# A change to a kernel

A Trainium2 kernel in Tile. Each change is traced through the code before it is run; then its result is given, and at the end why.

## The inputs

From the reference program:

~~~python
kernel_name = 'mk_conv_attn_hybrid_d4_conv_nhwc96_1f976d'
~~~

The reference program's inputs, by name, type and shape:

~~~text
x: float32 [4, 64, 64, 96]
L0_conv_in_proj_w: float32 [384, 96]
L0_conv_conv_w: float32 [192, 1, 3, 3]
L0_conv_conv_b: float32 [192]
L0_conv_x_proj_weight: float32 [4, 38, 192]
L0_conv_dt_projs_weight: float32 [4, 192, 6]
L0_conv_dt_projs_bias: float32 [4, 192]
L0_conv_A_logs: float32 [768, 16]
L0_conv_Ds: float32 [768]
L0_conv_out_norm_w: float32 [192]
L0_conv_out_norm_b: float32 [192]
L0_conv_out_proj_w: float32 [96, 192]
L1_conv_in_proj_w: float32 [768, 192]
L1_conv_conv_w: float32 [384, 1, 3, 3]
L1_conv_conv_b: float32 [384]
L1_conv_x_proj_w: float32 [4, 44, 384]
L1_conv_dt_w: float32 [4, 384, 12]
L1_conv_dt_b: float32 [4, 384]
L1_conv_A_logs: float32 [1536, 16]
L1_conv_Ds: float32 [1536]
L1_conv_out_norm_w: float32 [384]
L1_conv_out_norm_b: float32 [384]
L1_conv_out_proj_w: float32 [192, 384]
L2_attn_Wqkv: float32 [96, 288]
L2_attn_bqkv: float32 [288]
L2_attn_Wff: float32 [96, 96]
L2_attn_bff: float32 [96]
L2_ffn_W1: float32 [384, 96]
L2_ffn_b1: float32 [384]
L2_ffn_W2: float32 [96, 384]
L2_ffn_b2: float32 [96]
L3_attn_Wqkv: float32 [96, 288]
L3_attn_bqkv: float32 [288]
L3_attn_Wff: float32 [96, 96]
L3_attn_bff: float32 [96]
L3_ffn_W1: float32 [384, 96]
L3_ffn_b1: float32 [384]
L3_ffn_W2: float32 [96, 384]
L3_ffn_b2: float32 [96]
~~~

## The kernel

This version passes the check below. Parts that the changes do not touch are left out, as marked.

~~~python
from contextlib import ExitStack
import concourse.bass as bass
import concourse.tile as tile
from concourse import mybir
F32 = mybir.dt.float32
F16 = mybir.dt.float16
F8 = mybir.dt.float8e5
AF = mybir.ActivationFunctionType
ALU = mybir.AluOpType
AX = mybir.AxisListType
PSUM = bass.MemoryType.PSUM
DRAM = bass.MemoryType.DRAM
ET = mybir.EngineType
IN_ORDER = {ET.PE, ET.DVE, ET.Activation, ET.Pool}
NB, HH, WW, CH = 4, 64, 64, 96
LTOK = HH * WW
WF = WW // 2 + 1
NST = 16
C, P = 3, 128
SM = 512
LATE, BURST = "late", "burst"
RATES = [1.75, 2.3, 2.47, 2.47, 2.47, 2.47]
EXP_LN = "natural_log_exp_and_others"
class Cfg:
    def __init__(self, pre, NI, KI, NR, nat, R, parts, rows, segs, eps):
        self.pre = pre
        self.NI, self.PI, self.KI = NI, P // NI, KI
        self.DI = C * self.PI
        self.NR, self.L, self.nat = NR, NR * 64, nat
        self.R, self.M = R, R + 2 * NST
        self.parts = parts
        self.rows = [(sum(rows[:i]), n) for i, n in enumerate(rows)]
        self.segs = [(sum(segs[:i]), n) for i, n in enumerate(segs)]
        self.eps = eps
CFG0 = Cfg("l0", 2, 1, HH, 0, 6, [(0, 32), (32, 64)], [8] * 8, [512] * 8, 1e-5)
CFG1 = Cfg("l1", 1, 2, WF, 1, 12, [(0, WF)], [8, 8, 6, 6, 5], [512, 512, 384, 384, 320], 1e-5)
def spread(flat, n, inner):
    return flat.rearrange("p (r i) -> p i r", i=inner)
class Env:
    def __init__(self, tc, psum, wide=1):
        self.tc, self.nc, self.psum, self.wide = tc, tc.nc, psum, wide
        self.later, self.queue, self.done = [], [], {None}
        self.key = self.task = self.wants = None
    def defer(self, fn):
        self.later.append(fn)
    def pool(self, name):
        return self.tc.tile_pool(name=name, bufs=1, reuse_waits="tile")
    def add(self, key, task):
        self.queue.append((key, task))
    def flush(self):
        later, self.later = self.later, []
        for fn in later:
            fn()
# ... lines 54 to 69 left out
    def require(self, key):
        while key not in self.done:
            self.step(self.wants)
    def finish(self):
        while self.task is not None or self.queue:
            self.step(self.wants)
def together(tasks, width):
    tasks, active = list(tasks), []
    while tasks or active:
        while tasks and len(active) < width:
            active.append(tasks.pop(0))
        for task in list(active):
            try:
                yield next(task)
            except StopIteration:
                active.remove(task)
class Block:
    def __init__(self, tc, pool, cfg, w, ident, dram):
        self.tc, self.nc, self.cfg, self.dram, self.w = tc, tc.nc, cfg, dram, w
        self.ident = ident
        nc = tc.nc
        def load(name, shape, src=None):
            t = pool.tile(list(shape), F32, name=f"{cfg.pre}_{name}", tag=f"{cfg.pre}{name}")
            nc.sync.dma_start(out=t, in_=w[name] if src is None else src)
            return t
        self.xpw = load("xpw", (P, C, 4, cfg.NI * cfg.M))
        self.dtw = load("dtw", (cfg.NI * cfg.M, 4, C * P))
        self.dtb = load("dtb", (P, C, 4))
        self.conv_b = load("conv_b", (P, C))
        self.lnw = load("lnw", (P, C))
        self.lnb = load("lnb", (P, C))
        self.mean_w = load("mean_w", (P, P))
        self.A = load("alog", (P, C, 4, NST))
        nc.scalar.activation(self.A, self.A, AF.Exp)
        nc.vector.tensor_scalar(self.A, self.A, -1.0, None, ALU.mult)
        self.eps = pool.tile([P, 1], F32, name=cfg.pre + "_eps", tag=cfg.pre + "eps")
        nc.vector.memset(self.eps, cfg.eps)
        self.skip = pool.tile([P, C, P], F32, name=cfg.pre + "_skip", tag=cfg.pre + "skip")
        self.diag = dram.tile([P, C, 9, P], F32, name=cfg.pre + "_diagd", tag=cfg.pre + "diagd")
        with tc.tile_pool(name=cfg.pre + "ini", bufs=1) as ip:
            ds = ip.tile([P, C, 4], F32, name=cfg.pre + "_ds", tag="ds")
            nc.sync.dma_start(out=ds, in_=w["ds"])
            dsum = ip.tile([P, C], F32, name=cfg.pre + "_dsum", tag="dsum")
            nc.vector.tensor_reduce(dsum, ds, AX.X, ALU.add)
            convw = self.convw = pool.tile([P, C, 9], F32, name=cfg.pre + "_convw", tag=cfg.pre + "convw")
            nc.sync.dma_start(out=convw, in_=w["conv_w"])
            for c in range(C):
                nc.vector.tensor_scalar(self.skip[:, c, :], ident, dsum[:, c : c + 1], None, ALU.mult)
                diag = ip.tile([P, 9, P], F32, name=f"{cfg.pre}_diag{c}", tag="diag", bufs=2)
                for t in range(9):
                    nc.vector.tensor_scalar(diag[:, t, :], ident, convw[:, c, t : t + 1], None, ALU.mult)
                nc.sync.dma_start(out=self.diag[:, c], in_=diag)
    def dram_tile(self, name, shape, g, bufs=NB):
        pre = self.cfg.pre
        return self.dram.tile(list(shape), F32, name=f"{pre}_{name}_{g}", tag=f"{pre}{name}", bufs=bufs)
    def in_proj(self, out, wi, half, xin, n):
        cfg = self.cfg
        for i in range(cfg.NI):
            for ki in range(cfg.KI):
                if i or ki:
                    yield
                self.nc.tensor.matmul(
                    out[i * cfg.PI : (i + 1) * cfg.PI, :n],
                    wi[:, ki, half, :],
                    xin[:, max(i, ki), :n],
                    start=(ki == 0),
                    stop=(ki == cfg.KI - 1),
                )
    def visits(self, E, sp, wi, xf, blocks, half, nm, w, done):
        def load(r, n):
            x = sp.tile([CH, 2, 512], F32, name=f"xi{half}_{nm}_{r}", tag=f"xin{w}", bufs=2)
            self.nc.sync.dma_start(out=x[:, :, : n * 64], in_=xf[:, :, r * 64 : (r + n) * 64])
            return x
        nxt = load(*blocks[0])
        yield
        yield
        for b, (r, n) in enumerate(blocks):
            x, nxt = nxt, load(*blocks[b + 1]) if b + 1 < len(blocks) else None
            pi = E.psum(f"pi{half}_{nm}_{r}")
            yield from self.in_proj(pi, wi, half, x, n * 64)
            E.defer(lambda r=r, n=n, pi=pi: done(r, n, pi))
            yield
    def in_weights(self, sp, g, c, w):
        cfg = self.cfg
        wi = sp.tile([CH, cfg.KI, 2, cfg.PI], F32, name=f"{cfg.pre}_wi_{g}_{c}", tag=f"wi{w}", bufs=2)
        self.nc.sync.dma_start(out=wi, in_=self.w["inw"][:, :, :, c, :])
        return wi
    def project(self, E, g, io):
        nc, cfg = self.nc, self.cfg
        NR, xf, W = cfg.NR, io["xf"], min(E.wide, C)
        io["u"] = u = [self.dram_tile(f"u{j}", (P, C, cfg.L), g) for j in range(2)]
        PR = max(b - a for a, b in cfg.parts)
        def chunk(sp, c, w):
            vector = W > 1 and c > 0
            if not vector:
                diag = sp.tile([P, 9, P], F32, name=f"{cfg.pre}_dg_{g}_{c}", tag="diag")
                nc.sync.dma_start(out=diag, in_=self.diag[:, c])
            wi = self.in_weights(sp, g, c, w)
            for p0, p1 in cfg.parts:
                nm, pr = f"{cfg.pre}_{g}_{c}_{p0}", p1 - p0
                pad = sp.tile([P, PR + 2, 66], F32, name=f"pad_{nm}", tag=f"pad{w}")
                nc.gpsimd.memset(pad[:, : pr + 2, 0:1], 0.0)
                nc.gpsimd.memset(pad[:, : pr + 2, 65:66], 0.0)
                if p0 == 0:
                    nc.gpsimd.memset(pad[:, 0, :], 0.0)
                if p1 == NR:
                    nc.gpsimd.memset(pad[:, pr + 1, :], 0.0)
                def to_pad(r, n, pi):
                    nc.scalar.copy(
                        pad[:, r - p0 + 1 : r - p0 + 1 + n, 1:65],
                        pi[:, : n * 64].rearrange("p (r w) -> p r w", w=64),
                    )
                lo, hi = max(p0 - 1, 0), min(p1 + 1, NR)
                blocks = [(r, min(8, hi - r)) for r in range(lo, hi, 8)]
                if blocks[-1][1] < 4 and len(blocks) > 1:
                    cut = hi - lo
                    k = len(blocks)
                    sizes = [cut // k + (i < cut % k) for i in range(k)]
                    blocks = [(lo + sum(sizes[:i]), s) for i, s in enumerate(sizes)]
                yield from self.visits(E, sp, wi, xf, blocks, 0, nm, w, to_pad)
                uh = sp.tile([P, PR * 64], F32, name=f"uh_{nm}", tag=f"h{w}", bufs=2)
                def to_u(r, n, pc):
                    nc.scalar.activation(
                        uh[:, (r - p0) * 64 : (r - p0 + n) * 64], pc[:, : n * 64], AF.Identity,
                        bias=self.conv_b[:, c : c + 1],
                    )
                for t in range(9 if vector else 0):
                    dy, dx = divmod(t, 3)
                    o = uh[:, : pr * 64].rearrange("p (r w) -> p r w", w=64)
                    v = pad[:, dy : dy + pr, dx : dx + 64]
                    k = self.convw[:, c, t : t + 1]
                    if t == 0:
                        yield
                        nc.vector.tensor_scalar(o, v, k, self.conv_b[:, c : c + 1], ALU.mult, ALU.add)
                    else:
                        nc.vector.scalar_tensor_tensor(o, v, k, o, ALU.mult, ALU.add)
                    yield
                for r, n in cfg.rows:
                    if vector or not p0 <= r < p1:
                        continue
# ... lines 210 to 229 left out
                if W == 1:
                    yield from self.flip_part(sp, g, c, p0, p1, uh, u[1 - cfg.nat])
        with E.pool(f"{cfg.pre}pj{g}") as sp:
            yield from together([chunk(sp, c, c % W) for c in range(C)], W)
            if W > 1:
                nc.scalar.preload_act_table_set(EXP_LN)
    def flip_part(self, sp, g, c, p0, p1, uh, out):
        nc, cfg = self.nc, self.cfg
        pr, PR = p1 - p0, max(b - a for a, b in cfg.parts)
        ut = sp.tile([P, 64, PR], F32, name=f"ut_{cfg.pre}_{g}_{c}_{p0}", tag="h0", bufs=2)
        for w in range(0, 64, 8):
            yield LATE
            nc.gpsimd.tensor_copy(
                ut[:, w : w + 8, :pr],
                uh[:, : pr * 64].rearrange("p (r w) -> p w r", w=64)[:, w : w + 8, :],
            )
        nc.sync.dma_start(
            out=out[:, c, :].rearrange("p (w r) -> p w r", r=cfg.NR)[:, :, p0:p1], in_=ut[:, :, :pr]
        )
    def flip(self, E, g, io):
        cfg = self.cfg
        PR = max(b - a for a, b in cfg.parts)
        with E.pool(f"{cfg.pre}fl{g}") as sp:
            for c in range(C):
                for p0, p1 in cfg.parts:
                    uh = sp.tile([P, PR * 64], F32, name=f"fl_{cfg.pre}_{g}_{c}_{p0}", tag="h0", bufs=2)
                    n = (p1 - p0) * 64
                    self.nc.sync.dma_start(out=uh[:, :n], in_=io["u"][cfg.nat][:, c, p0 * 64 : p1 * 64])
                    yield
                    yield
                    yield from self.flip_part(sp, g, c, p0, p1, uh, io["u"][1 - cfg.nat])
        yield
    def gate(self, E, g, io):
        nc, cfg = self.nc, self.cfg
        io["gz"] = gz = self.dram_tile("gz", (P, C, cfg.L), g)
        PR = max(b - a for a, b in cfg.parts)
        with E.pool(f"{cfg.pre}gt{g}") as sp:
            for c in range(C):
                wi = self.in_weights(sp, g, c, 0)
                for p0, p1 in cfg.parts:
                    nm, pr = f"{cfg.pre}_{g}_{c}_{p0}", p1 - p0
                    zh = sp.tile([P, PR * 64], F32, name=f"zh_{nm}", tag="h0", bufs=2)
                    def to_z(r, n, pz):
                        nc.scalar.copy(zh[:, (r - p0) * 64 : (r - p0 + n) * 64], pz[:, : n * 64])
                    blocks = [(r, n) for r, n in cfg.rows if p0 <= r < p1]
                    yield from self.visits(E, sp, wi, io["xf"], blocks, 1, nm, 0, to_z)
                    yield BURST
                    nc.scalar.activation(zh[:, : pr * 64], zh[:, : pr * 64], AF.Silu)
# ... lines 278 to 280 left out
    def gated(self, E, g, io, out_proj):
        nc, cfg = self.nc, self.cfg
        yn, yo = io["y"][cfg.nat], io["y"][1 - cfg.nat].rearrange("k (w r) c -> r w k c", r=cfg.NR)
        u, gz = io["u"][cfg.nat], io["gz"]
        with E.pool(f"{cfg.pre}nm{g}") as sp:
            wo = sp.tile([P, C, self.w["wo"].shape[2]], F32, name=f"{cfg.pre}_wo_{g}", tag="wo")
            nc.sync.dma_start(out=wo, in_=self.w["wo"])
            tiles = [
                (b, i, r + i, min(2, n - i)) for b, (r, n) in enumerate(cfg.rows) for i in range(0, n, 2)
            ]
            def load(b, i, r, n):
                nm = f"{cfg.pre}_{g}_{r}"
                yt = sp.tile([P, 2, 2, C * P], F32, name=f"yt_{nm}", tag="yt", bufs=2)
                nc.sync.dma_start(
                    out=yt[: n * 64, 0], in_=yn[:, r * 64 : (r + n) * 64, :].rearrange("k t c -> t k c")
                )
                for m in range(n):
                    nc.sync.dma_start(out=yt[m * 64 : (m + 1) * 64, 1], in_=yo[r + m])
                ut = sp.tile([P, C, P], F32, name=f"ut_{nm}", tag="ut", bufs=2)
                nc.sync.dma_start(out=ut[:, :, : n * 64], in_=u[:, :, r * 64 : (r + n) * 64])
                return yt, ut
            todo = iter(tiles)
            nxt = load(*next(todo))
            yield
            yield
            yield
            for b, (r, nr) in enumerate(cfg.rows):
                n = nr * 64
                nm = f"{cfg.pre}_{g}_{r}"
                z = sp.tile([P, C, 512], F32, name=f"zb_{nm}", tag="zb")
                nc.sync.dma_start(out=z[:, :, :n], in_=gz[:, :, r * 64 : r * 64 + n])
                y = sp.tile([P, C, 512], F32, name=f"yb_{nm}", tag="yb")
                for i in range(0, nr, 2):
                    m = min(2, nr - i) * 64
                    yt, ut = nxt
                    more = next(todo, None)
                    nxt = load(*more) if more else None
                    ps = E.psum(f"py_{nm}_{i}")[:, : C * P].rearrange("p (c t) -> p c t", c=C)
                    for c in range(C):
# ... lines 320 to 323 left out
                    for c in range(C):
                        for k in range(4):
                            nc.tensor.matmul(
# ... lines 327 to 329 left out
                                start=False,
                                stop=(c == C - 1 and k == 3),
                                is_transpose=True,
                            )
# ... lines 334 to 344 left out
                sq = sp.tile([P, C, 512], F32, name=f"sq_{nm}", tag="sq")
# ... lines 346 to 351 left out
                ln = sp.tile([P, 512], F32, name=f"ln_{nm}", tag="ln")
                nc.scalar.activation(ln[:, :n], pv[:, :n], AF.Ln, bias=self.eps)
                nc.scalar.activation(pv[:, :n], ln[:, :n], AF.Exp, scale=-0.5)
                yield
                for c in range(C):
                    nc.vector.scalar_tensor_tensor(
                        y[:, c, :n], y[:, c, :n], self.lnw[:, c : c + 1], pv[:, :n], ALU.mult, ALU.mult
                    )
                yield LATE
                for c in range(C):
                    nc.vector.scalar_tensor_tensor(
                        y[:, c, :n], y[:, c, :n], self.lnb[:, c : c + 1], z[:, c, :n], ALU.add, ALU.mult
                    )
                yield
                yield from out_proj(E, sp, wo, y, r, nr)
class Phase:
    def __init__(self, blk, g, io, needs, side, rate):
        self.blk, self.g, self.io, self.needs, self.side, self.rate = blk, g, io, needs, side, rate
class Seg:
    def __init__(self, ph, k, a, S, first, last):
        self.ph, self.blk, self.cfg = ph, ph.blk, ph.blk.cfg
        self.k, self.a, self.S, self.first, self.last = k, a, S, first, last
        self.rev = k >= 2
        self.nm = f"{self.cfg.pre}_{ph.g}_{k}_{a}"
        self.blocks = [(t, min(P, S - t)) for t in range(0, S, P)]
        full = S // P
        self.runs = [(0, full, P)] + ([(full, full + 1, S % P)] if S % P else [])
        self.bx, self.b, self.c, self.u, self.after = {}, {}, {}, None, None
class Step:
    def __init__(self, z, q, c):
        self.z, self.q, self.c = z, q, c
        self.nm = f"{z.nm}_{q}_{c}"
def scans(tc, ctx, phases, ident):
    nc = tc.nc
    NBK = SM // P
    NQ = NST // 4
    sp = ctx.enter_context(tc.tile_pool(name="scan", bufs=1))
    ps = ctx.enter_context(tc.tile_pool(name="scanps", bufs=1, space=PSUM))
    E = Env(tc, lambda name: ps.tile([P, 512], F32, name=name, tag="ms"))
    segs = []
    for ph in phases:
        for k in (0, 2, 1, 3):
            order = ph.blk.cfg.segs[::-1] if k >= 2 else ph.blk.cfg.segs
            segs += [Seg(ph, k, a, S, i == 0, i == len(order) - 1) for i, (a, S) in enumerate(order)]
    for z, after in zip(segs, segs[1:]):
        z.after = after
    def load_u(z):
        z.u = sp.tile([P, C, SM], F32, name=f"us_{z.nm}", tag="us")
        nc.sync.dma_start(out=z.u[:, :, : z.S], in_=z.ph.io["u"][z.k % 2][:, :, z.a : z.a + z.S])
    def prepare(z):
        blk, cfg, k, S, nm = z.blk, z.cfg, z.k, z.S, z.nm
        rows = cfg.NI * cfg.M
        def room():
            return ps.tile([P, 512], F32, name=f"pp_{nm}", tag="pp")
        z.xd = blk.dram_tile("xd", (rows, SM), nm, bufs=4)
        if z.u is None:
            load_u(z)
            yield
            yield
            yield
        u = z.u
        px = room()
        for c in range(C):
            nc.tensor.matmul(px[:rows, :S], blk.xpw[:, c, k, :], u[:, c, :S], start=(c == 0), stop=(c == C - 1))
            yield
        yield
        xs = sp.tile([P, SM], F32, name=f"xs_{nm}", tag="xs", bufs=2)
        nc.scalar.copy(xs[:rows, :S], px[:rows, :S])
        nc.sync.dma_start(out=z.xd[:, :S], in_=xs[:rows, :S])
        yield
        z.delta = sp.tile([P, C, SM], F32, name=f"delta_{nm}", tag="delta", bufs=2)
        for c in range(C):
            pd = room()
            nc.tensor.matmul(pd[:, :S], blk.dtw[:, k, c * P : (c + 1) * P], xs[:rows, :S], start=True, stop=True)
            yield
            yield
# ... lines 428 to 434 left out
        pb = room()
        pbv = pb[:, : NBK * rows].rearrange("p (b m) -> p b m", b=NBK)
        for i, (t, n) in enumerate(z.blocks):
            nc.tensor.transpose(pbv[:n, i, :], xs[:rows, t : t + n], ident[:rows, :rows])
        z.bt = sp.tile([P, NBK, rows], F32, name=f"bt_{nm}", tag=f"bt{cfg.pre}", bufs=2)
        yield
# ... lines 441 to 446 left out
        z.du = sp.tile([P, C, SM], F32, name=f"du_{nm}", tag="du", bufs=2)
        nc.vector.tensor_tensor(z.du[:, :, :S], z.delta[:, :, :S], u[:, :, :S], ALU.mult)
        if z.after and z.after.ph.needs[z.after.k % 2] in E.done:
            load_u(z.after)
        yield
        z.dut = sp.tile([P, NBK, C, P], F32, name=f"dut_{nm}", tag="dut", bufs=2)
        for c in range(C):
            pt = room().rearrange("p (b d) -> p b d", b=NBK)
            for i, (t, n) in enumerate(z.blocks):
                nc.tensor.transpose(pt[:n, i, :], z.du[:, c, t : t + n], ident)
            yield
            for lo, hi, n in z.runs:
                nc.scalar.copy(z.dut[:n, lo:hi, c], pt[:n, lo:hi, :])
    def broadcast(z, n, what):
        cfg, S = z.cfg, z.S
        NI, PI = cfg.NI, cfg.PI
        t = sp.tile([P, 2, SM], F32, name=f"bc{what}_{z.nm}_{n}", tag=f"bc{what}", bufs=2 + 2 * what)
        for i in range(NI):
            r = i * cfg.M + cfg.R + what * NST + n
            nc.sync.dma_start(
                out=t[i * PI : (i + 1) * PI, :, :S],
                in_=z.xd[r : r + 2, :S].rearrange("(o n) l -> o n l", o=1).to_broadcast([PI, 2, S]),
            )
        return t
    def fetch(z, q):
        z.c[q] = [broadcast(z, 4 * q + 2 * j, 1) for j in range(2)]
        z.b[q] = broadcast(z, 4 * q + 2, 0)
    def make_bx(z, q):
        NI, PI, M, R = z.cfg.NI, z.cfg.PI, z.cfg.M, z.cfg.R
        for j in range(2):
            t = sp.tile([P, NBK, C, P], F32, name=f"bx_{z.nm}_{q}_{j}", tag="bx", bufs=4)
            z.bx[q, j] = t
            for b, (_, n) in enumerate(z.blocks):
                for i in range(NI):
                    m = i * M + R + 4 * q + j
                    ch = slice(i * PI, (i + 1) * PI)
                    nc.scalar.activation(
                        t[:n, b, :, ch], z.dut[:n, b, :, ch], AF.Copy, scale=z.bt[:n, b, m : m + 1]
                    )
                    yield
    def take(gen, n):
        for _ in range(n):
            next(gen, None)
    def drain(gen):
        for _ in gen:
            pass
    def room(st, j):
        return ps.tile([P, 512], F32, name=f"ab_{st.nm}_{j}", tag="ab", bufs=3)
    def transposed(st, j):
        pb = room(st, j)
        for b, (t, n) in enumerate(st.z.blocks):
            nc.tensor.transpose(pb[:, t : t + n], st.z.bx[st.q, j][:n, b, st.c], ident[:n, :n])
        return pb
    def exp(out, st, n):
        z = st.z
        nc.scalar.activation(
            out, z.delta[:, st.c, : z.S], AF.Exp, scale=z.blk.A[:, st.c, z.k, n : n + 1]
        )
    def front_x(st):
        st.ax = sp.tile([P, 2, SM], F32, name=f"ax_{st.nm}", tag="ax", bufs=2)
        for j in range(2):
            exp(st.ax[:, j, : st.z.S], st, 4 * st.q + j)
    def front_y(st, j):
        st.ay[j] = room(st, 2 + j)
        exp(st.ay[j][:, : st.z.S], st, 4 * st.q + 2 + j)
    def front_b(st):
        S = st.z.S
        st.hy = sp.tile([P, 2, SM], F32, name=f"hy_{st.nm}", tag="hy")
        for j in range(2):
            nc.gpsimd.tensor_tensor(
                st.hy[:, j, :S], st.z.du[:, st.c, :S], st.z.b[st.q][:, j, :S], ALU.mult
            )
    def scan(st, h, j, a, b, n):
        z = st.z
        step = -1 if z.rev else 1
        nc.vector.tensor_tensor_scan(
            h[:, j, : z.S][:, ::step],
            a[:, : z.S][:, ::step],
            b[:, : z.S][:, ::step],
            0.0 if z.first else z.state[st.c][:, n : n + 1],
            ALU.mult,
            ALU.add,
        )
    def keep_state(copy, st, h, n0):
        z = st.z
        if not z.last:
            e = 0 if z.rev else z.S - 1
            copy(
                z.state[st.c][:, n0 : n0 + 2].rearrange("p (j o) -> p j o", o=1), h[:, :, e : e + 1]
            )
    def accumulate(st, hc, n0):
        z = st.z
        for j in range(2):
            blocks = list(enumerate(z.blocks))
            for b, (t, n) in blocks[:: 1 - 2 * j]:
                nc.tensor.matmul(
                    z.acc[st.c][:n, b, :],
                    hc[:, j, t : t + n],
                    ident,
                    start=(n0 + j == 0 and b == 0),
                    stop=(n0 + j == NST - 1 and b == 0),
                    is_transpose=True,
                )
    def open_segment(z, before):
        if z.first:
            z.state = [
                sp.tile([P, NST], F32, name=f"state_{z.nm}_{c}", tag=f"state{c}", bufs=2) for c in range(C)
            ]
        else:
            z.state = before.state
        z.acc = [
            ps.tile([P, 512], F32, name=f"acc_{z.nm}_{c}", tag=f"acc{c}").rearrange("p (b d) -> p b d", b=NBK)
            for c in range(C)
        ]
    def close_chunk(st):
        z, c = st.z, st.c
        y = sp.tile([P, NBK, P], F32, name=f"y_{st.nm}", tag="y", bufs=2)
        for lo, hi, n in z.runs:
            nc.scalar.copy(y[:n, lo:hi], z.acc[c][:n, lo:hi])
            t = z.a + lo * P
            nc.sync.dma_start(
                out=z.ph.io["y"][z.k % 2][z.k // 2, t : t + (hi - lo) * n, c * P : (c + 1) * P].rearrange(
                    "(b p) d -> p b d", p=n
                ),
                in_=y[:n, lo:hi],
            )
    steps = [Step(z, q, c) for z in segs for q in range(NQ) for c in range(C)]
    none = iter(())
    with tc.manual_schedule(engines=IN_ORDER):
        drain(prepare(segs[0]))
        drain(make_bx(segs[0], 0))
        fetch(segs[0], 0)
        st = steps[0]
        st.px, st.ay = [transposed(st, j) for j in range(2)], {}
        front_x(st)
        front_b(st)
        front_y(st, 0)
        closing = None
        bgen, pgen, pwants, at, due = make_bx(segs[0], 1), none, None, 0, 0.0
        def prepare_more(kind):
            nonlocal pwants
            if pwants not in (None, kind):
                return False
            pwants = next(pgen, LATE)
            return True
        def slot(kind, hold=False):
            nonlocal due
            if hold:
                E.flush()
                return
            prepare_more(kind)
            due = min(due + st.z.ph.rate / 3, 3.0)
            if due >= 1.0:
                due -= E.step(kind)
        def burst():
            if BURST in (pwants, E.wants):
                E.flush()
            if pwants is BURST:
                return prepare_more(BURST)
            if E.wants is BURST:
                E.step(BURST)
                return True
            return False
        for i, st in enumerate(steps):
            z, q, c, S = st.z, st.q, st.c, st.z.S
            nxt = steps[i + 1] if i + 1 < len(steps) else None
            if q == 0 and c == 0:
                after = z.after
                if at == 0 or z.ph is not segs[at - 1].ph:
                    if closing:
                        close_chunk(closing)
                        closing = None
                    z.ph.io["y"] = [z.blk.dram_tile(f"y{j}", (2, z.cfg.L, C * P), z.ph.g) for j in range(2)]
                    for fn, arg in z.ph.side:
                        E.add((fn, arg), fn(E, arg))
                open_segment(z, segs[at - 1] if at else None)
                if after:
                    E.require(after.ph.needs[after.k % 2])
                pgen, pwants = prepare(after) if after else none, None
                at += 1
            if c == 0:
                if q + 1 < NQ:
                    fetch(z, q + 1)
                elif after:
                    drain(pgen)
                    bgen = make_bx(after, 0)
                    fetch(after, 0)
            per = -(-2 * z.cfg.NI * NBK // C)
            hx = sp.tile([P, 2, SM], F32, name=f"hx_{st.nm}", tag="hx")
            scan(st, hx, 0, st.ax[:, 0], st.px[0], 4 * q)
            front_y(st, 1)
            if nxt:
                nxt.ay = {}
                front_x(nxt)
            long = burst()
            scan(st, hx, 1, st.ax[:, 1], st.px[1], 4 * q + 1)
            slot(None)
            if nxt:
                if c == C - 1:
                    drain(bgen)
                    if q + 2 < NQ:
                        bgen = make_bx(z, q + 2)
                    elif q + 1 == NQ:
                        bgen = make_bx(nxt.z, 1)
                nxt.px = [transposed(nxt, 0)]
            hcx = sp.tile([P, 2, SM], F32, name=f"hcx_{st.nm}", tag="hcx", bufs=2)
            nc.gpsimd.tensor_tensor(hcx[:, :, :S], hx[:, :, :S], z.c[q][0][:, :, :S], ALU.mult)
            keep_state(nc.gpsimd.tensor_copy, st, hx, 4 * q)
            first = 0 if long else per - per // 2
            take(bgen, first)
            scan(st, st.hy, 0, st.ay[0], st.hy[:, 0], 4 * q + 2)
            if nxt:
                nxt.px.append(transposed(nxt, 1))
            slot(None, hold=long)
            scan(st, st.hy, 1, st.ay[1], st.hy[:, 1], 4 * q + 3)
            keep_state(nc.gpsimd.tensor_copy if long else nc.scalar.copy, st, st.hy, 4 * q + 2)
            if nxt:
                front_y(nxt, 0)
            take(bgen, per - first)
            if closing:
                close_chunk(closing)
            accumulate(st, hcx, 4 * q)
            slot(LATE)
            hcy = sp.tile([P, 2, SM], F32, name=f"hcy_{st.nm}", tag="hcy", bufs=2)
            nc.vector.tensor_tensor(hcy[:, :, :S], st.hy[:, :, :S], z.c[q][1][:, :, :S], ALU.mult)
            if nxt:
                front_b(nxt)
            accumulate(st, hcy, 4 * q + 2)
            closing = st if q == NQ - 1 else None
        close_chunk(closing)
        E.finish()
def normalized(E, ins, grp, eps, g, images, out, dram):
    nc = E.nc
    xn = dram.tile([CH, len(images), LTOK], F32, name=f"xn_{g}", tag="xn", bufs=NB)
    out["xf"] = xn
    bufs = 3 if E.wide == 1 else 16
    with E.pool(f"gn{g}") as sp:
        kept = {}
        def load(b, q):
            if E.wide > 1 and (b, q) in kept:
                return kept[b, q]
            x = sp.tile([CH, 512], F32, name=f"gx{int((b, q) in kept)}_{b}_{q}", tag="gx", bufs=bufs)
            nc.sync.dma_start(out=x, in_=ins["xT"][b, :, q * 512 : (q + 1) * 512])
            kept[b, q] = x
            return x
# ... lines 692 to 696 left out
        for i, b in enumerate(images):
            st = sp.tile([CH, 8, 6], F32, name=f"gst_{b}", tag="gst", bufs=2)
# ... lines 699 to 702 left out
            mv = sp.tile([CH, 2], F32, name=f"gmv_{b}", tag="gmv", bufs=2)
# ... lines 704 to 708 left out
            gm = sp.tile([CH, 2], F32, name=f"gm_{b}", tag="gm", bufs=2)
            nc.vector.tensor_copy(gm[:, 0:1], pg[:CH, 0:1])
            dv = sp.tile([CH, 1], F32, name=f"gdv_{b}", tag="gdv", bufs=2)
            nc.vector.tensor_tensor(dv, mv[:, 0:1], gm[:, 0:1], ALU.subtract)
            nc.vector.scalar_tensor_tensor(dv, dv, dv, mv[:, 1:2], ALU.mult, ALU.add)
            yield
            pv = E.psum(f"pgv_{b}")
            nc.tensor.matmul(pv[:CH, 0:1], grp, dv, start=True, stop=True)
            yield
            nc.scalar.activation(gm[:, 1:2], pv[:CH, 0:1], AF.Ln, bias=eps[:CH])
            nc.scalar.activation(gm[:, 1:2], gm[:, 1:2], AF.Exp, scale=-0.5)
            yield
            for q in range(8):
                x = load(b, q)
                yield LATE
                nc.vector.tensor_scalar(x, x, gm[:, 0:1], gm[:, 1:2], ALU.subtract, ALU.mult)
                nc.sync.dma_start(out=xn[:, i, q * 512 : (q + 1) * 512], in_=x)
        yield
def out0(images, ins, x0):
    def task(E, blk, sp, wo, y, r, nr):
        nc = E.nc
        PI = blk.cfg.PI
        tok = slice(r * 64, (r + nr) * 64)
        for i, b in enumerate(images):
            xr = sp.tile([P, 4, CH], F32, name=f"xr_{b}_{r}", tag="xr", bufs=2)
            nc.sync.dma_start(out=xr, in_=ins["x"][b, tok, :].rearrange("(t p) c -> p t c", p=P))
            po = E.psum(f"po_{b}_{r}")[:, : 4 * CH].rearrange("p (t c) -> p t c", t=4)
            half = slice(i * PI, (i + 1) * PI)
            for m in range(4):
                for c in range(C):
# ... lines 739 to 750 left out
def out1(att, b):
    def task(E, blk, sp, wo, y, r, nr):
        nc = E.nc
        a = sp.tile([HH, 8, 2 * CH], F32, name=f"ab_{b}_{r}", tag="ab")
        for i0 in range(0, nr, 2):
            m = min(2, nr - i0)
            po = E.psum(f"po1_{b}_{r}_{i0}")[:HH, : 4 * CH].rearrange("p (k c) -> p k c", k=2)
            for i in range(m):
                if i:
                    yield
                for c in range(C):
                    nc.tensor.matmul(
                        po[:, i, :],
                        y[:, c, (i0 + i) * HH : (i0 + i + 1) * HH],
                        wo[:, c, :],
                        start=(c == 0),
# ... lines 767 to 772 left out
def fourier(E, cst, x, b, dram, out):
    nc = E.nc
    xf = dram.tile([CH, 2, WF * HH], F32, name=f"xf_{b}", tag="xf", bufs=NB)
    out["xf"] = xf
    G = 12
    with E.pool(f"ff{b}") as sp:
        fw = sp.tile([WW, 2 * WF], F32, name=f"fw_{b}", tag="fw")
        nc.sync.dma_start(out=fw, in_=cst["fw"])
        fh = sp.tile([HH, 2, 2 * HH], F32, name=f"fh_{b}", tag="fh")
        nc.sync.dma_start(out=fh, in_=cst["fh"])
        z = sp.tile([HH, 2 * WF, CH], F32, name=f"z_{b}", tag="z")
        def load(c0):
            t = sp.tile([WW, HH, G], F32, name=f"xw_{b}_{c0}", tag="xw", bufs=2)
            nc.sync.dma_start(out=t, in_=x.rearrange("(h w) c -> w h c", w=WW)[:, :, c0 : c0 + G])
            return t
        nxt = load(0)
        yield
        yield
        for c0 in range(0, CH, G):
            xw, nxt = nxt, load(c0 + G) if c0 + G < CH else None
            for i0 in range(0, G, 6):
                pz = E.psum(f"pfz_{b}_{c0}_{i0}")[:HH, : 12 * WF].rearrange("p (c k) -> p c k", c=6)
                for i in range(6):
                    nc.tensor.matmul(pz[:, i, :], xw[:, :, i0 + i], fw, start=True, stop=True)
# ... lines 797 to 801 left out
        for k0 in range(0, WF, 4):
            nk = min(4, WF - k0)
            px = E.psum(f"pfx_{b}_{k0}").rearrange("p (k r h) -> p k r h", k=4, r=2)
            for i in range(nk):
                o = px[:CH, i, :, :].rearrange("p r h -> p (r h)")
                nc.tensor.matmul(o, z[:, k0 + i, :], fh[:, 0, :], start=True, stop=False)
                nc.tensor.matmul(o, z[:, WF + k0 + i, :], fh[:, 1, :], start=False, stop=True)
                if i == 1 and nk > 2:
                    yield
            def put(k0=k0, nk=nk, px=px):
                xo = sp.tile([CH, 2, 4, HH], F32, name=f"xo_{b}_{k0}", tag="xo", bufs=2)
                nc.scalar.copy(xo[:, :, :nk, :], px[:CH, :nk].rearrange("p k r h -> p r k h"))
                nc.sync.dma_start(
                    out=xf[:, :, k0 * HH : (k0 + nk) * HH], in_=xo[:, :, :nk, :].rearrange("p r k h -> p r (k h)")
                )
            E.defer(put)
            yield
        yield
def inverse(E, cst, att, x, b, x1):
    nc = E.nc
    G = 32
    with E.pool(f"fi{b}") as sp:
        ih = sp.tile([HH, 2, 2 * HH], F32, name=f"ih_{b}", tag="ih")
        nc.sync.dma_start(out=ih, in_=cst["ih"])
        iw = sp.tile([WF, 2, WW], F32, name=f"iw_{b}", tag="iw")
        nc.sync.dma_start(out=iw, in_=cst["iw"])
        for c0 in range(0, CH, G):
            a = sp.tile([HH, WF, 2, G], F32, name=f"at_{b}_{c0}", tag="at")
# ... lines 830 to 833 left out
            v = sp.tile([WF, G, 2, HH], F32, name=f"v_{b}_{c0}", tag="v")
            for i0 in range(0, G, 4):
                pv = E.psum(f"piv_{b}_{c0}_{i0}").rearrange("p (c r h) -> p c r h", c=4, r=2)
                for i in range(4):
                    o = pv[:WF, i, :, :].rearrange("p r h -> p (r h)")
                    nc.tensor.matmul(o, a[:, :, 0, i0 + i], ih[:, 0, :], start=True, stop=False)
                    nc.tensor.matmul(o, a[:, :, 1, i0 + i], ih[:, 1, :], start=False, stop=True)
                    if i == 1:
                        yield
                E.defer(lambda i0=i0, pv=pv, v=v: nc.scalar.copy(v[:, i0 : i0 + 4], pv[:WF]))
                yield
            HC = 16
            for h0 in range(0, HH, HC):
                xr = sp.tile([WW, HC, G], F32, name=f"xr1_{b}_{c0}_{h0}", tag="xr", bufs=2)
# ... lines 848 to 862 left out
NT = LTOK // P
def tokens(E, ins, consts, ident, x1, b, out):
    nc = E.nc
    A = CH + 1
    with E.pool(f"tk{b}") as sp:
        eps = sp.tile([P, 1], F32, name=f"tk_eps_{b}", tag="eps")
        nc.vector.memset(eps, 1e-5)
        mask = sp.tile([CH, CH], F32, name=f"tk_mask_{b}", tag="mask")
        nc.sync.dma_start(out=mask, in_=consts["head_mask"])
        x = sp.tile([P, NT, CH], F32, name=f"tok_{b}", tag="tok")
        nc.sync.dma_start(out=x, in_=x1.rearrange("(p t) c -> p t c", t=NT))
        xn = sp.tile([P, NT, A], F32, name=f"xn_{b}", tag="xn")
# ... lines 875 to 877 left out
        def layer_norm(nm):
            Q = 8
            parts = []
            def scale(part, ts):
                t0, v = part
                for t in ts:
                    nc.scalar.activation(xn[:, t0 + t, :CH], xn[:, t0 + t, :CH], AF.Copy, scale=v[:, t : t + 1])
            n = NT // Q
            for i in range(n + 2):
# ... lines 887 to 889 left out
                if i < n:
                    t0 = i * Q
                    s = sp.tile([P, 2, Q], F32, name=f"lns_{nm}_{t0}", tag="lns", bufs=3)
# ... lines 893 to 905 left out
                if i < n:
                    sq = sp.tile([P, Q, CH], F32, name=f"lnq_{nm}_{t0}", tag="lnq", bufs=2)
                    nc.scalar.activation(sq, xq, AF.Square)
                if i >= 1:
# ... lines 910 to 912 left out
                    scale(parts[i - 1], range(4))
        def small(rows, lhs, rhs, name, into):
            pw = E.psum(name)[:rows, : rhs.shape[1]]
            nc.tensor.matmul(pw, lhs, rhs, start=True, stop=True)
            E.defer(lambda: into(pw))
        for ly in (2, 3):
            nm = f"{b}_{ly}"
            wq = sp.tile([A, 3 * CH], F32, name=f"wqkv_{nm}", tag="wqkv")
            nc.sync.dma_start(out=wq, in_=ins[f"l{ly}_wqkv"])
            wqt = sp.tile([CH, A], F32, name=f"wqt_{nm}", tag="wqt")
            nc.sync.dma_start(out=wqt, in_=ins[f"l{ly}_wqt"])
            wff = sp.tile([CH, CH], F32, name=f"wff_{nm}", tag="wff")
            nc.sync.dma_start(out=wff, in_=ins[f"l{ly}_wff"])
            bff = sp.tile([A, CH], F32, name=f"bff_{nm}", tag="bff")
            nc.sync.dma_start(out=bff, in_=ins[f"l{ly}_bff"])
            q = {}
            for name, shape in (("w1", [CH, 4 * CH]), ("w2", [P, 3, CH]), ("b1", [P, 3]), ("b2", [P, CH])):
                t = sp.tile(shape, F32, name=f"{name}_{nm}", tag=name)
                src = ins[f"l{ly}_{name}"]
                nc.sync.dma_start(out=t, in_=src.to_broadcast([P, CH]) if name == "b2" else src)
                q[name] = sp.tile(shape, F8, name=f"q{name}_{nm}", tag=f"q{name}")
# ... lines 934 to 944 left out
            gs = sp.tile([A, A], F32, name=f"gs_{nm}", tag="gs")
            nc.scalar.copy(gs, pg)
            yield
            gv = sp.tile([A, CH], F32, name=f"gv_{nm}", tag="gv")
            small(A, gs, wq[:, 2 * CH : 3 * CH], f"pgv_{nm}", lambda t: nc.scalar.copy(gv, t))
            yield
            mt = sp.tile([CH, CH], F32, name=f"mt_{nm}", tag="mt")
            small(CH, gv, wq[:, CH : 2 * CH], f"pm_{nm}", lambda t: nc.vector.tensor_tensor(mt, t, mask, ALU.mult))
            yield
            pw = sp.tile([CH, CH], F32, name=f"pws_{nm}", tag="pws")
            small(CH, mt, wff, f"pw_{nm}", lambda t: nc.scalar.copy(pw, t))
            yield
            wo = sp.tile([A, CH], F32, name=f"wo_{nm}", tag="wo")
            small(A, wqt, pw, f"pe_{nm}", lambda t: nc.vector.tensor_tensor(wo, t, bff, ALU.add))
            yield
            for g in range(NT // 4):
# ... lines 961 to 963 left out
                xt = sp.tile([A, 512], F32, name=f"xt_{nm}_{g}", tag="xt", bufs=2)
# ... lines 965 to 973 left out
            for g in range(NT // 4):
# ... lines 975 to 977 left out
                x8 = sp.tile([CH, 512], F8, name=f"x8_{nm}_{g}", tag="x8", bufs=2)
                E.defer(lambda x8=x8, pt=pt: nc.vector.tensor_copy(x8, pt, saturate=False))
                yield
                h16 = sp.tile([P, 3, 512], F16, name=f"h16_{nm}_{g}", tag="h16")
                h8 = sp.tile([P, 3, 512], F8, name=f"h8_{nm}_{g}", tag="h8")
# ... lines 983 to 1003 left out
                y16 = sp.tile([P, 4, CH], F16, name=f"y16_{nm}_{g}", tag="y16")
# ... lines 1005 to 1013 left out
def build(tc, ins, consts, out):
    nc = tc.nc
    with ExitStack() as ctx:
        cp = ctx.enter_context(tc.tile_pool(name="const", bufs=1))
        dram = ctx.enter_context(tc.tile_pool(name="dram", bufs=1, space=DRAM))
        nc.scalar.preload_act_table_set(EXP_LN)
        ident = cp.tile([P, P], F32, name="ident", tag="ident")
        nc.sync.dma_start(out=ident, in_=consts["ident"])
        grp = cp.tile([CH, CH], F32, name="grp", tag="grp")
        nc.sync.dma_start(out=grp, in_=consts["group"])
        geps = cp.tile([P, 1], F32, name="geps", tag="geps")
        nc.vector.memset(geps, 1e-5)
        pairs = [dict(images=range(2 * g, 2 * g + 2)) for g in range(2)]
        def begin0(E, g):
            io = pairs[g]
            yield from normalized(E, ins, grp, geps, g, io["images"], io, dram)
            yield from blk[0].project(E, g, io)
        def alone(ctx, task, arg):
            ps = ctx.enter_context(tc.tile_pool(name="aloneps", bufs=8, space=PSUM))
            E = Env(tc, lambda name: ps.tile([P, 512], F32, name=name, tag="ps"), wide=4)
            E.add(None, task(E, arg))
            return E
# ... lines 1036 to 1042 left out
        x0 = [dram.tile([LTOK, CH], F32, name=f"x0_{b}", tag=f"x0_{b}") for b in range(NB)]
        x1 = [dram.tile([LTOK, CH], F32, name=f"x1_{b}", tag=f"x1_{b}") for b in range(NB)]
        single = [dict() for _ in range(NB)]
        def flip0(E, g):
            yield from blk[0].flip(E, g, pairs[g])
        def gate0(E, g):
            yield from blk[0].gate(E, g, pairs[g])
        def end0(E, g):
            io = pairs[g]
            put = out0(io["images"], ins, x0)
            yield from blk[0].gated(
                E, g, io, lambda E, *a: put(E, blk[0], *a)
            )
            yield
        def begin1(E, b):
            io = single[b]
            yield from fourier(E, consts, x0[b], b, dram, io)
            yield from blk[1].project(E, b, io)
            yield from blk[1].gate(E, b, io)
        def end1(E, b):
            io = single[b]
            att = dram.tile([HH, WF, 2 * CH], F32, name=f"att_{b}", tag="att", bufs=NB)
            put = out1(att, b)
            yield from blk[1].gated(
                E, b, io, lambda E, *a: put(E, blk[1], *a)
            )
            yield
            yield from inverse(E, consts, att, x0[b], b, x1[b])
            yield from tokens(E, ins, consts, ident, x1[b], b, out)
# ... lines 1072 to 1109 left out
def _block_inputs(np, cfg, g):
    NI, PI, M, R = cfg.NI, cfg.PI, cfg.M, cfg.R
    def chan(v):
        v = v.reshape((C, PI) + v.shape[1:])
        v = v.transpose((1, 0) + tuple(range(2, v.ndim)))
        return np.concatenate([v] * NI)
    def dirs(v):
        v = v.reshape((4, cfg.DI) + v.shape[1:])
        return chan(v.transpose((1, 0) + tuple(range(2, v.ndim))))
# ... lines 1119 to 1147 left out
def kernel(**inputs):
# ... lines 1149 to 1156 left out
    for cfg, pre, names in (
        (CFG0, "L0_conv_", ("x_proj_weight", "dt_projs_weight", "dt_projs_bias")),
        (CFG1, "L1_conv_", ("x_proj_w", "dt_w", "dt_b")),
    ):
# ... lines 1161 to 1175 left out
    for into, group in ((ins, data), (consts, _constants(np))):
        for name, v in group.items():
            v = np.ascontiguousarray(v)
            arrays[f"in_{name}"] = v
            into[name] = nc.dram_tensor(
                f"in_{name}", v.shape, mybir.dt.from_np(v.dtype), kind="ExternalInput"
            ).ap()
    out = nc.dram_tensor("out_0", (NB, LTOK, CH), F32, kind="ExternalOutput").ap()
# ... lines 1184 to 1188 left out
~~~

## The check

Each version is built for the chip and then run in the instruction-level simulator with its race detector on. The run must end, and the outputs must be finite and agree with the reference within bounds. A version can fail by a data race, a semaphore race, a deadlock, NaN or inf, wrong values, a read of memory that it has not written, or a refusal by the build. The simulator fills memory that was never written with NaN and refuses most reads of bytes that still belong to an earlier tile. Tile gives a tile its slot at its first write; tiles of one tag take their slots in the order in which the code first writes them, while other ready work may be reordered; a deadlock over slots is found when the kernel is built.

## Change 1, to the kernel above

~~~diff
--- before.py
+++ after.py
@@ -22,8 +22,8 @@
 RATES = [1.75, 2.3, 2.47, 2.47, 2.47, 2.47]
 EXP_LN = "natural_log_exp_and_others"
 class Cfg:
-    def __init__(self, pre, NI, KI, NR, nat, R, parts, rows, segs, eps):
-        self.pre = pre
+    def __init__(self, pre, NI, KI, NR, nat, R, parts, rows, segs, eps, NX):
+        self.pre, self.NX = pre, NX
         self.NI, self.PI, self.KI = NI, P // NI, KI
         self.DI = C * self.PI
         self.NR, self.L, self.nat = NR, NR * 64, nat
@@ -32,8 +32,8 @@
         self.rows = [(sum(rows[:i]), n) for i, n in enumerate(rows)]
         self.segs = [(sum(segs[:i]), n) for i, n in enumerate(segs)]
         self.eps = eps
-CFG0 = Cfg("l0", 2, 1, HH, 0, 6, [(0, 32), (32, 64)], [8] * 8, [512] * 8, 1e-5)
-CFG1 = Cfg("l1", 1, 2, WF, 1, 12, [(0, WF)], [8, 8, 6, 6, 5], [512, 512, 384, 384, 320], 1e-5)
+CFG0 = Cfg("l0", 2, 1, HH, 0, 6, [(0, 32), (32, 64)], [8] * 8, [512] * 8, 1e-5, 2)
+CFG1 = Cfg("l1", 1, 2, WF, 1, 12, [(0, WF)], [8, 8, 6, 6, 5], [512, 512, 384, 384, 320], 1e-5, 3)
 def spread(flat, n, inner):
     return flat.rearrange("p (r i) -> p i r", i=inner)
 class Env:
@@ -415,7 +415,7 @@
             nc.tensor.matmul(px[:rows, :S], blk.xpw[:, c, k, :], u[:, c, :S], start=(c == 0), stop=(c == C - 1))
             yield
         yield
-        xs = sp.tile([P, SM], F32, name=f"xs_{nm}", tag="xs", bufs=2)
+        xs = sp.tile([P, SM], F32, name=f"xs_{nm}", tag="xs")
         nc.scalar.copy(xs[:rows, :S], px[:rows, :S])
         nc.sync.dma_start(out=z.xd[:, :S], in_=xs[:rows, :S])
         yield
@@ -457,23 +457,23 @@
             yield
             for lo, hi, n in z.runs:
                 nc.scalar.copy(z.dut[:n, lo:hi, c], pt[:n, lo:hi, :])
-    def broadcast(z, n, what):
+    def broadcast(z, n, what, m=2):
         cfg, S = z.cfg, z.S
         NI, PI = cfg.NI, cfg.PI
         t = sp.tile([P, 2, SM], F32, name=f"bc{what}_{z.nm}_{n}", tag=f"bc{what}", bufs=2 + 2 * what)
         for i in range(NI):
             r = i * cfg.M + cfg.R + what * NST + n
             nc.sync.dma_start(
-                out=t[i * PI : (i + 1) * PI, :, :S],
-                in_=z.xd[r : r + 2, :S].rearrange("(o n) l -> o n l", o=1).to_broadcast([PI, 2, S]),
+                out=t[i * PI : (i + 1) * PI, 2 - m :, :S],
+                in_=z.xd[r : r + m, :S].rearrange("(o n) l -> o n l", o=1).to_broadcast([PI, m, S]),
             )
         return t
     def fetch(z, q):
         z.c[q] = [broadcast(z, 4 * q + 2 * j, 1) for j in range(2)]
-        z.b[q] = broadcast(z, 4 * q + 2, 0)
+        z.b[q] = broadcast(z, 4 * q + z.cfg.NX, 0, 4 - z.cfg.NX)
     def make_bx(z, q):
         NI, PI, M, R = z.cfg.NI, z.cfg.PI, z.cfg.M, z.cfg.R
-        for j in range(2):
+        for j in range(z.cfg.NX):
             t = sp.tile([P, NBK, C, P], F32, name=f"bx_{z.nm}_{q}_{j}", tag="bx", bufs=4)
             z.bx[q, j] = t
             for b, (_, n) in enumerate(z.blocks):
@@ -506,13 +506,16 @@
         st.ax = sp.tile([P, 2, SM], F32, name=f"ax_{st.nm}", tag="ax", bufs=2)
         for j in range(2):
             exp(st.ax[:, j, : st.z.S], st, 4 * st.q + j)
+    def front_z(st):
+        st.az = sp.tile([P, SM], F32, name=f"az_{st.nm}", tag="az")
+        exp(st.az[:, : st.z.S], st, 4 * st.q + 2)
     def front_y(st, j):
         st.ay[j] = room(st, 2 + j)
         exp(st.ay[j][:, : st.z.S], st, 4 * st.q + 2 + j)
     def front_b(st):
         S = st.z.S
         st.hy = sp.tile([P, 2, SM], F32, name=f"hy_{st.nm}", tag="hy")
-        for j in range(2):
+        for j in range(st.z.cfg.NX - 2, 2):
             nc.gpsimd.tensor_tensor(
                 st.hy[:, j, :S], st.z.du[:, st.c, :S], st.z.b[st.q][:, j, :S], ALU.mult
             )
@@ -578,6 +581,7 @@
         fetch(segs[0], 0)
         st = steps[0]
         st.px, st.ay = [transposed(st, j) for j in range(2)], {}
+        assert segs[0].cfg.NX == 2
         front_x(st)
         front_b(st)
         front_y(st, 0)
@@ -631,7 +635,8 @@
                     drain(pgen)
                     bgen = make_bx(after, 0)
                     fetch(after, 0)
-            per = -(-2 * z.cfg.NI * NBK // C)
+            NX, zb = z.cfg.NX, z if q + 1 < NQ else after
+            per = -(-zb.cfg.NX * zb.cfg.NI * len(zb.blocks) // C) if zb else 0
             hx = sp.tile([P, 2, SM], F32, name=f"hx_{st.nm}", tag="hx")
             scan(st, hx, 0, st.ax[:, 0], st.px[0], 4 * q)
             front_y(st, 1)
@@ -654,21 +659,31 @@
             keep_state(nc.gpsimd.tensor_copy, st, hx, 4 * q)
             first = 0 if long else per - per // 2
             take(bgen, first)
-            scan(st, st.hy, 0, st.ay[0], st.hy[:, 0], 4 * q + 2)
+            hcy = sp.tile([P, 2, SM], F32, name=f"hcy_{st.nm}", tag="hcy", bufs=2)
+            if NX == 3:
+                scan(st, st.hy, 0, st.az, st.px[2], 4 * q + 2)
+                nc.gpsimd.tensor_tensor(hcy[:, 0, :S], st.hy[:, 0, :S], z.c[q][1][:, 0, :S], ALU.mult)
+            else:
+                scan(st, st.hy, 0, st.ay[0], st.hy[:, 0], 4 * q + 2)
             if nxt:
                 nxt.px.append(transposed(nxt, 1))
             slot(None, hold=long)
             scan(st, st.hy, 1, st.ay[1], st.hy[:, 1], 4 * q + 3)
             keep_state(nc.gpsimd.tensor_copy if long else nc.scalar.copy, st, st.hy, 4 * q + 2)
             if nxt:
-                front_y(nxt, 0)
+                if nxt.z.cfg.NX == 3:
+                    nxt.px.append(transposed(nxt, 2))
+                    front_z(nxt)
+                else:
+                    front_y(nxt, 0)
             take(bgen, per - first)
             if closing:
                 close_chunk(closing)
             accumulate(st, hcx, 4 * q)
             slot(LATE)
-            hcy = sp.tile([P, 2, SM], F32, name=f"hcy_{st.nm}", tag="hcy", bufs=2)
-            nc.vector.tensor_tensor(hcy[:, :, :S], st.hy[:, :, :S], z.c[q][1][:, :, :S], ALU.mult)
+            nc.vector.tensor_tensor(
+                hcy[:, NX - 2 :, :S], st.hy[:, NX - 2 :, :S], z.c[q][1][:, NX - 2 :, :S], ALU.mult
+            )
             if nxt:
                 front_b(nxt)
             accumulate(st, hcy, 4 * q + 2)
~~~

### Trace

1. The diff, hunk by hunk.
   - `Cfg` gains `NX`: 2 for CFG0, 3 for CFG1.
   - `xs` drops from two slots to one (2 KiB per partition less).
   - `broadcast` gains `m` and fills rows `2 - m :` of its `[P, 2, SM]` tile. `fetch` passes `4*q + NX` and `4 - NX`.
   - `make_bx` makes `NX` tiles per quarter; tag `bx` keeps `bufs=4`.
   - `front_z` adds tag `az` (2 KiB, one slot), written by ScalarE. `front_b` fills `hy[:, NX-2:]`.
   - An assert checks the first segment. `per` is recomputed from `zb`.
   - For `NX == 3`, scan 2 reads `st.az` and `st.px[2]`, and GpSimd writes `hcy[:, 0]`. The next step gets a third `transposed` in tag `ab` and `front_z` in place of `front_y(nxt, 0)`. VectorE's `hcy` product covers `NX - 2 :`.

2. `broadcast`. For CFG1 and q=0, B starts at n=3 with m=1: `r = i*M + R + 3`, written into row 1. `front_b` then reads only j=1. For CFG0, n=2 and m=2 write rows 0 and 1 as before. C calls keep m=2. Every row read is written.

3. `xs` with one slot. Its readers are the DMA into `z.xd`, the `dtw` matmuls and the transposes into `pb`, all issued inside the same `prepare`. The next `prepare` starts after `drain(pgen)` of this one, so the next `nc.scalar.copy` into `xs` waits only on issued readers. Space is even: 2 KiB goes and `az` brings 2 KiB.

4. Operands of the new scan and product. `st.az[:, :S]` is SBUF, `st.px[2]` is the only PSUM tensor input of that scan, and the output `hy[:, 0]` is SBUF. The Trainium skill's PSUM page allows VectorE one PSUM tensor input. The GpSimd product reads `hy` and `z.c[q][1]`, both SBUF, so the rule that GpSimd cannot touch PSUM is kept. `hcy[:, 0]` by GpSimd and `hcy[:, 1]` by VectorE are both written before `accumulate(st, hcy, ...)`.

5. Is `px[2]` or `az` missing at a change of phase? In the last CFG0 step, `nxt.z.cfg.NX == 3`, so `nxt.px.append(transposed(nxt, 2))` and `front_z(nxt)` run there. The last step of all has `after` None, hence `zb` None and `per` 0. The names hold.

6. Tag `ab`, three slots, in a CFG1 step. On entry px0, px1 and px2 of `st` fill them. `front_y(st, 1)` takes px0's slot after scan 0. `transposed(nxt, 0)` takes px1's after scan 1, `transposed(nxt, 1)` takes px2's after scan 2, and `transposed(nxt, 2)` takes that of `ay[1]` after scan 3. Taken alone, this ring turns. The order of first writes is ay1(st), px0(nxt), px1(nxt), px2(nxt).

7. Tag `bx`, four slots, with three tiles per quarter. For CFG1 with S=512, `per = ceil(3*1*4/3) = 4`, and one tile is four activations (four blocks, NI=1). So `take` makes exactly one tile per step, split 2 + 2 when `long` is false.
   - Last CFG0 quarter: q=3 holds two `bx` tiles. At (3,0) `bgen = make_bx(after, 0)`. Tile A0 is written at (3,0), and A1 at (3,1), in the two free slots.
   - At (3,2), `drain(bgen)` writes A2. The CFG0 tiles have had their last reads at (3,1), where `transposed(nxt, ...)` served step (3,2). A2 therefore gets a slot. Then `bgen = make_bx(nxt.z, 1)`, and `take` writes B0 in the other.
   - All four slots now hold A0, A1, A2 and B0.

8. First CFG1 step (0,0): `take(bgen, first)` with first=2 issues the first ScalarE activation of B1. It needs A0's slot. When is A0 last read? `transposed` reads `st.z.bx[st.q, j]` for each c. A0 is read for c=0 at (3,2), for c=1 at step (0,0), and for c=2 at step (0,1), by `nxt.px = [transposed(nxt, 0)]`. So a ScalarE write issued in step (0,0) waits for a TensorE read issued in step (0,1).

9. Could TensorE reach that read without ScalarE? The loop is under `tc.manual_schedule(engines=IN_ORDER)`, and `IN_ORDER` holds PE, DVE, Activation and Pool, so nothing behind the B1 write on ScalarE may pass it. The remaining TensorE work of (0,0) can proceed: `front_x` for the next step and `front_y(st, 1)` were issued before the blocked write. In (0,1), scan 0 of `hx` can run on the finished `ax` and px0. Next in tag `ab` comes the tile of `front_y(st, 1)`, first written by ScalarE's `exp`, which stands behind the blocked B1 write. `transposed(nxt, 0)` of (0,1) takes its `ab` slot after that tile, since tiles of one tag are first written in code order. TensorE therefore waits for ScalarE.

10. The cycle: B1's write (ScalarE) waits for A0's release; that waits for `transposed((0,2), 0)` (TensorE); that waits for its turn in tag `ab` behind `front_y` of step (0,1) (ScalarE); that stands behind B1's write. If `long` is true, first is 0 and the B1 writes move to the second `take` of (0,0), still before step (0,1), so the cycle is unchanged.

11. Does the old count agree? With two tiles per quarter, quarter q+1 takes two slots and q+2 takes the other two, filling all four with no wait on a live tile. Three per quarter would have three live, with the second tile of the next quarter due one step before any of them is freed. The same meeting recurs wherever a CFG1 quarter is prefetched at (q,2), so it does not hang on the phase change alone.

12. Remaining places. `keep_state` still reads both rows of `hy`, both written by scans. `accumulate` flags are unchanged, and both rows of `hcx` and `hcy` are full. Lines of `prepare`, `step` and the side tasks are partly left out; they can add ScalarE or TensorE work, but none of the printed lines removes a `bx` reader.

13. Weighing: indices, operands and space close. The certain fault is four `bx` slots under a three-tile quarter with in-order engines. It does not depend on timing, and the build's slot search meets it before any value is computed. The forecast is a deadlock at the first CFG1 quarter.

Verdict before the run: it deadlocks (chance of passing: 6 in 100).

### Result

The version deadlocked.

~~~text
DeadlockException: Deadlock detected!
Tile us_l1_0_0_1024_51978 (needed by I-51979, InstDMACopy from kernel.py::400) is waiting for a slot of tag 'us' of pool 'scan' (bufs=1); all of that tag's slots are held by us_l1_0_0_512_51108.
Tile hy_l1_0_0_0_0_1_51447 (needed by I-51448, InstTensorTensor from kernel.py::519) is waiting for a slot of tag 'hy' of pool 'scan' (bufs=1); all of that tag's slots are held by hy_l1_0_0_0_0_0_51357.
Tile yt_l0_1_4_51574 (needed by I-51575, InstDMACopy from kernel.py::294) is waiting for a slot of tag 'yt' of pool 'l0nm1' (bufs=2); all of that tag's slots are held by yt_l0_1_0_51400, yt_l0_1_2_51468.
Tile bc1_l1_0_0_0_8_51620 (needed by I-51621, InstDMACopy from kernel.py::466) is waiting for a slot of tag 'bc1' of pool 'scan' (bufs=4); all of that tag's slots are held by bc1_l1_0_0_0_0_51192, bc1_l1_0_0_0_2_51194, bc1_l1_0_0_0_4_51378, bc1_l1_0_0_0_6_51380.
Tile bc0_l1_0_0_0_11_51624 (needed by I-51625, InstDMACopy from kernel.py::466) is waiting for a slot of tag 'bc0' of pool 'scan' (bufs=2); all of that tag's slots are held by bc0_l1_0_0_0_3_51196, bc0_l1_0_0_0_7_51382.
Tile bx_l1_0_0_0_1_1_51414 (needed by I-51415, InstActivation from kernel.py::483) is waiting for a slot of tag 'bx' of pool 'scan' (bufs=4); all of that tag's slots are held by bx_l1_0_0_0_0_0_51226, bx_l1_0_0_0_0_1_51267, bx_l1_0_0_0_0_2_51313, bx_l1_0_0_0_1_0_51325.
Tile ut_l0_1_6_51688 (needed by I-51689, InstDMACopy from kernel.py::300) is waiting for a slot of tag 'ut' of pool 'l0nm1' (bufs=2); all of that tag's slots are held by ut_l0_1_2_51472, ut_l0_1_4_51578.
Tile zb_l0_1_8_52408 (needed by I-52409, InstDMACopy from kernel.py::311) is waiting for a slot of tag 'zb' of pool 'l0nm1' (bufs=1); all of that tag's slots are held by zb_l0_1_0_51465.
Tile xr_2_8_53254 (needed by I-53255, InstDMACopy from kernel.py::749) is waiting for a slot of tag 'xr' of pool 'l0nm1' (bufs=2); all of that tag's slots are held by xr_2_0_52290, xr_3_0_52350.
[cut]
~~~

## Trying a fix

Steps 8 to 10 found it: `bx_l1_0_0_0_1_1_51414`, needed by I-51415, is their B1; the four holders are A0, A1, A2 and B0. A repair must write B1 after A0's last read; omitting step (0,0)'s takes does so without enlarging the `bx` ring.

~~~diff
--- before.py
+++ after.py
@@ -637,5 +637,5 @@
                     fetch(after, 0)
             NX, zb = z.cfg.NX, z if q + 1 < NQ else after
-            per = -(-zb.cfg.NX * zb.cfg.NI * len(zb.blocks) // C) if zb else 0
+            per = -(-zb.cfg.NX * zb.cfg.NI * len(zb.blocks) // C) if zb and (NX == 2 or c or q + 1 == NQ) else 0
             hx = sp.tile([P, 2, SM], F32, name=f"hx_{st.nm}", tag="hx")
             scan(st, hx, 0, st.ax[:, 0], st.px[0], 4 * q)
~~~

For CFG1, tile 0 of the next quarter takes the fourth slot at c=2, tile 1 follows `transposed(nxt, 0)` at c=1, and `drain` writes tile 2 at the next c=2. At q=3 the generator starts at c=0, so its take stays. Every slot wait then points to earlier code, and no space is added. A fault in left-out lines or a space total that the deadlock hid remains possible, but passing is likelier. Chance of passing: 83 in 100.

The patched version passed the check.

The patch cures the fault: the pass confirms that this order builds and computes, though it was not run on a chip. It gives up the CFG1 prefetch at c=0 of quarters 0, 1 and 2; `make_bx(z, 3)` starts at (1,2), so step (2,0) loses its takes as well. The word “must” in the try holds for four slots only: a fifth `bx` slot, if space allowed it, would let B1 be written before A0's last read. The third tile now falls to `drain` before the next quarter's first transpose. “Every slot wait then points to earlier code” is recounted for `bx` alone; the waits of other tags, and any in left-out lines, were not recounted. No printed line shows another place to mend.

## Why change 1 failed

Tile frees a slot only after the last access to the tile that holds it, and `IN_ORDER` lets no later work on an engine pass a write that waits. Here the prefetch write of B1 stands in the code before the read that frees its slot, and that read waits for ScalarE work behind the write, so neither can go. Before the change, two tiles of the current quarter and two of the next fitted the four `bx` slots, so no prefetch waited for a tile still to be read.

On a chip. The build stops while the instructions are being ordered, so no program exists and nothing reaches a chip.

The trace in hindsight. The forecast was right. Steps 7, 8 and 10 decided it. Step 9 is loosely worded where it sets `front_x` and `front_y` beside the remaining TensorE work: both issue ScalarE activations. The conclusion stands, since they come before the blocked write. That TensorE and scan 0 of (0,1) get as far as step 9 says rests on printed lines only; work inserted by the left-out lines could stop them earlier.

The trace did not mention the held `hy`, which the message shows; its likely holder is `keep_state` through `nc.scalar.copy`, behind the same write. Step 11's recurrence in later quarters was not run. The operands and indices of steps 2 and 4 were tested by the patched version, which keeps those lines and passed.

To carry over. When a change makes more tiles of one tag per round under in-order engines, list for each prefetch the tile whose slot it takes, and check that this tile's last reader is issued before the prefetch write or, if it is issued later, that it waits, directly or through other work, neither for that write nor for anything behind it on the same engine.
